# A change to a kernel

A Trainium2 kernel in raw Bass. Each change is traced through the code before it is run; then its result is given, and at the end why.

## The inputs

From the reference program:

~~~python
kernel_name = 'mk_flamingo_gated_d1_seqx_r8_4a3878'
~~~

The reference program's inputs, by name, type and shape:

~~~text
x: float32 [16, 128, 128]
ctx_1024: float32 [16, 128, 128]
g_xattn: float32 [1]
g_ffn: float32 [1]
L0_xattn_Wq: float32 [128, 128]
L0_xattn_bq: float32 [128]
L0_xattn_Wk: float32 [128, 128]
L0_xattn_bk: float32 [128]
L0_xattn_Wv: float32 [128, 128]
L0_xattn_bv: float32 [128]
L0_xattn_Wo: float32 [128, 128]
L0_xattn_bo: float32 [128]
L0_ffn_gate_w: float32 [128, 8]
L0_ffn_gate_b: float32 [8]
L0_ffn_w1: float32 [8, 128, 512]
L0_ffn_b1: float32 [8, 512]
L0_ffn_w2: float32 [8, 512, 128]
L0_ffn_b2: float32 [8, 128]
~~~

## The kernel

This version passes the check below. Parts that the changes do not touch are left out, as marked.

~~~python
import numpy as np
import concourse.bass as bass
from concourse import mybir
from contextlib import ExitStack
SEQS, QLEN, D = 16, 128, 128
HEADS, HD = 16, 8
EXPERTS, HID = 8, 512
TOKENS = SEQS * QLEN
P = 128
CHUNK = 4
CT = CHUNK * QLEN
CHUNKS = SEQS // CHUNK
PAIRS = HEADS // 2
TERMS = 6
STACK = 2 * TERMS * HD
NPART = 3
VW = HD + 1
HC = HID // P
CAP = TOKENS + P
TILES = TOKENS // P + EXPERTS - 1
RW = 2 * D + 1
WROW = HID + HC * D + HC
EPS = 1e-5
Q_TERM = [0, 0, 0, 1, 1, 2]
K_TERM = [0, 1, 2, 0, 1, 0]
def build(nc, io):
    fp32, bf16 = mybir.dt.float32, mybir.dt.bfloat16
    i32, u32 = mybir.dt.int32, mybir.dt.uint32
    ALU, ACT, AX = mybir.AluOpType, mybir.ActivationFunctionType, mybir.AxisListType
    ds = bass.ds
    parts_dram = {n: nc.dram_tensor(f"{n}_parts_dram", [2, NPART, HD * PAIRS, TOKENS], bf16, kind="Internal").ap()
                  for n in "kq"}
    rows_dram = nc.dram_tensor("rows_dram", [EXPERTS * CAP + P, RW], fp32, kind="Internal").ap()
    with ExitStack() as ctx:
        def sb(name, shape, dt=fp32):
            return ctx.enter_context(nc.sbuf_tensor(name, shape, dt))
        def sem(name):
            return ctx.enter_context(nc.semaphore(name))
# ... lines 39 to 43 left out
        gates = sb("gates", [P, 2])
        identb = sb("identb", [P, P], bf16)
        before = sb("before", [P, P], bf16)
        onesb = sb("onesb", [P, P], bf16)
        eights = sb("eights", [P, EXPERTS])
        region = sb("region", [P, EXPERTS])
        upto = sb("upto", [P, EXPERTS, EXPERTS])
        tiles_no = sb("tiles_no", [P, TILES])
        token_no = sb("token_no", [P, SEQS], i32)
        spare = sb("spare", [P, RW])
# ... lines 54 to 60 left out
        eps = sb("eps", [P, 1])
        xn = sb("xn", [P, CHUNK, D])
        xnT = sb("xnT", [P, CT])
        proj = {n: sb(f"{n}_proj", [P, CT]) for n in "kq"}
        rest = sb("rest", [P, CT])
        part = {n: sb(f"{n}_part", [P, NPART, CT], bf16) for n in "kq"}
        qst = sb("qst", [STACK + 2, PAIRS, 2, TOKENS], bf16)
        kst = sb("kst", [STACK + 2, PAIRS, TOKENS], bf16)
        vall = sb("vall", [P, SEQS, HEADS, VW])
        vcur = [sb(f"vcur{u}", [P, HEADS, VW]) for u in range(2)]
        smax = [sb(f"smax{u}", [P, HEADS]) for u in range(2)]
        nmax = [sb(f"nmax{u}", [P, 2, HEADS], bf16) for u in range(2)]
        nmaxT = [sb(f"nmaxT{u}", [2 * HEADS, P], bf16) for u in range(2)]
# ... lines 74 to 92 left out
        ntiles, ends, adjust = (sb(n, [P, EXPERTS]) for n in ("ntiles", "ends", "adjust"))
        tab8 = sb("tab8", [P, EXPERTS, EXPERTS])
        past = sb("past", [P, TILES, EXPERTS])
        past2 = sb("past2", [P, TILES, EXPERTS])
        tile_e, tile_r = sb("tile_e", [P, TILES]), sb("tile_r", [P, TILES])
        tab = sb("tab", [1, 2 * TILES + EXPERTS], i32)
        R = 3
        wexp = [sb(f"wexp{u}", [P, WROW]) for u in range(R)]
        b2x = [sb(f"b2x{u}", [P, D]) for u in range(R)]
        rows = [sb(f"rows{u}", [P, RW]) for u in range(R)]
        rowsT = [sb(f"rowsT{u}", [P, P]) for u in range(R)]
        hidT = [sb(f"hidT{u}", [P, HC, P]) for u in range(R)]
        yb = sb("yb", [P, D])
        result = [x[:, u, :] for u in range(R)]
        bank = [ctx.enter_context(nc.psum_tensor(f"bank{i}", [P, CT], fp32)) for i in range(8)]
        s_w = sem("weights_loaded")
        s_xin = sem("x_loaded")
        s_cin = sem("ctx_loaded")
        s_gates = sem("gates_ready")
        s_zero = sem("stack_zeroed")
# ... lines 113 to 128 left out
        s_s1 = sem("score_quarters_ready")
# ... lines 130 to 134 left out
        s_s2 = sem("shifted_quarters_ready")
# ... lines 136 to 156 left out
        s_rank = sem("ranks_ready")
        s_routed = sem("routed_rows_ready")
        s_scat = sem("routed_rows_scattered")
        s_tab = sem("tile_table_ready")
        s_pad = sem("pads_stored")
        s_tile = [sem(f"tile_loaded_{u}") for u in range(R)]
        s_tt = sem("rows_transposed")
        s_ttc = sem("rowsT_ready")
        s_up = sem("hidden_ready")
        s_ra = sem("relu_by_act")
        s_rv = sem("relu_by_dve")
        s_down = sem("expert_out_ready")
        s_yb = sem("biased_out_ready")
        s_res = sem("result_ready")
        s_out = [sem(f"result_stored_{u}") for u in range(R)]
        class Order:
            def __init__(self, eng):
                self.eng, self.n, self.base = eng, 0, 0
            def after(self, ins):
                self.n += 1
                ins.then_inc(s_chain, 1)
                self.eng.wait_ge(s_chain, self.base + self.n)
            def loop(self, i, length, since):
                self.base, self.n = since + i * length, 0
        def wait(eng, s, value):
            if not (isinstance(value, int) and value <= 0):
                eng.wait_ge(s, value)
        class Item:
            def __init__(self, n, lag, ring, i=None):
                if i is None:
                    self.no = n - lag
                    self.u, self.lap = self.no % ring, self.no // ring
                else:
                    k = n - lag
                    self.no, self.u, self.lap = ring * i + k, k % ring, i + k // ring
        def pipeline(eng, items, first, ring, one_step):
            def straight(n):
                one_step(lambda lag: Item(n, lag, ring) if 0 <= n - lag < items else None)
            for n in range(first):
                straight(n)
            with eng.Fori(0, (items - first) // ring) as i:
                for k in range(ring):
                    one_step(lambda lag: Item(first + k, lag, ring, i))
            for n in range(items, items + first):
                straight(n)
        LAG_MT, LAG_S2, LAG_PV, LAG_OUT = 1, 2, 3, 4
        LAG_UP, LAG_DOWN = 1, 2
        QUARTERS = 4
        def attention(eng, one_step):
            pipeline(eng, SEQS, LAG_OUT, 2, one_step)
        def experts(eng, one_step):
            pipeline(eng, TILES, LAG_DOWN + R, R, one_step)
        def tok(b):
            return ds(b * QLEN, QLEN)
        WEIGHTS = (("wq", wq), ("wk", wk), ("wv", wv), ("wo", wo), ("ident", ident), ("bq", bq), ("bk", bk),
                   ("identb", identb), ("before", before), ("gate_w", gate_w), ("eights", eights),
                   ("region", region), ("tiles_no", tiles_no), ("token_no", token_no), ("spare", spare))
        ROWS = (("bv", bv), ("bo", bo), ("gate_b", gate_b))
        ALL_W = 16 * (len(WEIGHTS) + 1 + len(ROWS) + 2)
        LOADS = 2 * (TERMS + 3)
        block = ctx.enter_context(nc.Block())
        @block.sync
        def _(sp):
            for c in range(CHUNKS):
                wait(sp, s_xin, 16 * c)
                sp.dma_start(x[:, CHUNK * c:CHUNK * (c + 1), :], io["x"][:, CHUNK * c:CHUNK * (c + 1), :]).then_inc(s_xin, 16)
                if c == 0:
                    for name, dst in WEIGHTS[:9]:
                        sp.dma_start(dst[:, :], io[name]).then_inc(s_w, 16)
            for c in range(CHUNKS):
                cols = ds(c * CT, CT)
                for n in "kq":
                    sp.wait_ge(s_part[n], c + 1)
                    for hp in range(2):
                        sp.dma_start(parts_dram[n][hp, :, :, cols].rearrange("s p t -> p s t"),
                                     part[n][64 * hp:64 * (hp + 1), :, :]).then_inc(s_store[n], 16)
                    sp.wait_ge(s_store[n], 32 * (c + 1))
                    if n == "q":
                        sp.wait_ge(s_zero, c + 1)
                    for hp in range(2):
                        src = parts_dram[n][hp].rearrange("s (d g) t -> (s d) g t", g=PAIRS)
                        row = hp * TERMS * HD
                        if n == "k":
                            for s0, parts in ((0, 3), (3, 2), (5, 1)):
                                sp.dma_start(kst[row + s0 * HD:row + (s0 + parts) * HD, :, cols],
                                             src[0:parts * HD, :, cols]).then_inc(s_stack, 16)
                        else:
                            for s, k in enumerate(Q_TERM):
                                sp.dma_start(qst[row + s * HD:row + (s + 1) * HD, :, hp, cols],
                                             src[k * HD:(k + 1) * HD, :, cols]).then_inc(s_stack, 16)
                sp.wait_ge(s_stack, 16 * LOADS * (c + 1))
                sp.sem_inc(s_seq, CHUNK)
            def one_step(item):
                if m := item(LAG_MT):
                    sp.wait_ge(s_mtc, m.no + 1)
                    sp.dma_start(qst[STACK:STACK + 2, :, :, tok(m.no)].rearrange("s g h t -> s (g h) t"),
                                 nmaxT[m.u][:, :]).then_inc(s_mrow[m.u], 16)
            attention(sp, one_step)
            sp.wait_ge(s_tab, 1)
            for e in range(EXPERTS):
                first = sp.value_load(tab[0:1, 2 * TILES + e:2 * TILES + e + 1], min_val=0, max_val=EXPERTS * CAP)
                sp.dma_start(rows_dram[ds(first, P), :], spare[:, :]).then_inc(s_pad, 16)
            sp.wait_ge(s_pad, 16 * EXPERTS)
            sp.wait_ge(s_spare, 16)
            sp.wait_ge(s_scat, 16 * SEQS)
            def load(item):
                if t := item(0):
                    e = sp.value_load(tab[0:1, ds(t.no, 1)], min_val=0, max_val=EXPERTS - 1)
                    first = sp.value_load(tab[0:1, ds(t.no + TILES, 1)], min_val=0, max_val=EXPERTS * CAP)
                    wait(sp, s_out[t.u], 16 * t.lap)
                    sp.dma_start(rows[t.u][:, :], rows_dram[ds(first, P), :]).then_inc(s_tile[t.u], 16)
                    sp.dma_start(wexp[t.u][:, :], io["wexp"][ds(e * P, P), :]).then_inc(s_tile[t.u], 16)
                    sp.dma_start(b2x[t.u][:, :], io["b2"][ds(e, 1), :].to_broadcast([P, D])).then_inc(s_tile[t.u], 16)
            experts(sp, load)
        @block.gpsimd
        def _(pool):
            u32z = qst[0:STACK, :, :, :].bitcast(u32)
            for c in range(CHUNKS):
                nc.gpsimd.memset(u32z[:, :, :, c * CT // 2:(c + 1) * CT // 2], 0).then_inc(s_zero, 1)
            pool.wait_ge(s_w, ALL_W)
            pool.dma_start(rows_dram[EXPERTS * CAP:EXPERTS * CAP + P, :], spare[:, :]).then_inc(s_spare, 16)
            for c in range(CHUNKS):
                pool.wait_ge(s_routed, c + 1)
                for t in range(CHUNK):
                    pool.indirect_dma_start(rows_dram, bass.IndirectOffsetOnAxis(ap=rowpos[:, t:t + 1], axis=0),
                                            routed[:, t, :], None).then_inc(s_scat, 16)
            for t in range(TILES):
                pool.wait_ge(s_res, t + 1)
                pool.indirect_dma_start(io["out"], bass.IndirectOffsetOnAxis(
                    ap=rows[t % R][:, 2 * D:RW].bitcast(u32), axis=0), result[t % R], None,
                    bounds_check=TOKENS - 1, oob_is_err=False).then_inc(s_out[t % R], 16)
            for u in range(R):
                pool.wait_ge(s_out[u], 16 * len(range(u, TILES, R)))
        @block.scalar
        def _(act):
            act.dma_start(ctxT[:, :], io["ctxT"]).then_inc(s_cin, 16)
            for name, dst in WEIGHTS[9:]:
                act.dma_start(dst[:, :], io[name]).then_inc(s_w, 16)
            act.dma_start(upto[:, :, :].rearrange("p a b -> p (a b)"), io["upto"]).then_inc(s_w, 16)
            for name, dst in ROWS:
                act.dma_start(dst[:, :], io[name].to_broadcast([P, dst.shape[1]])).then_inc(s_w, 16)
            for k, name in enumerate(("g_xattn", "g_ffn")):
                act.dma_start(gate_in[:, k:k + 1], io[name].to_broadcast([P, 1])).then_inc(s_w, 16)
            act.wait_ge(s_w, ALL_W)
            nc.scalar.activation(gates[:, :], gate_in[:, :], ACT.Tanh).then_inc(s_gates, 1)
            act.wait_ge(s_ones, 1)
            with act.Fori(0, CHUNKS) as c:
                act.wait_ge(s_var, c + 1)
                nc.scalar.activation(std[:, :], mv[:, :, 1], ACT.Sqrt, bias=eps[:, :]).then_inc(s_std, 1)
                act.wait_ge(s_xt, c + 1)
                act.wait_ge(s_proj["q"], c)
                nc.scalar.activation(xnT[:, :], bank[0][:, :], ACT.Copy).then_inc(s_xtc, 1)
                for n, b_, bias in (("k", 1, bk), ("q", 2, bq)):
                    act.wait_ge(s_proj[n], c + 1)
# ... lines 311 to 314 left out
            def one_step(item):
                if m := item(LAG_MT):
                    act.wait_ge(s_mt, m.no + 1)
                    wait(act, s_mrow[m.u], 16 * m.lap)
                    nc.scalar.activation(nmaxT[m.u][:, :], bank[6][0:2 * HEADS, 0:P // 2].bitcast(bf16), ACT.Copy)\
                      .then_inc(s_mtc, 1)
                for h in range(2):
                    if s := item(LAG_S2):
                        if h == 0:
                            wait(act, s_pv, s.no - 1)
                        for t in (2 * h, 2 * h + 1):
                            act.wait_ge(s_s2, QUARTERS * s.no + t + 1)
                            nc.scalar.activation(probs[s.u][:, 4 * t:4 * t + 4, :].rearrange("p h q -> p (h q)"),
                                                 bank[2 + t % 2][:, :], ACT.Exp, scale=HD ** -0.5).then_inc(s_exp, 1)
                    if h == 0 and (o := item(LAG_OUT)):
                        act.wait_ge(s_ht, o.no + 1)
                        wait(act, s_wo, o.no)
                        nc.scalar.activation(headsT[:, :], bank[6][:, 128:256], ACT.Copy).then_inc(s_htc, 1)
                if v := item(LAG_PV):
                    act.wait_ge(s_pv, v.no + 1)
                    wait(act, s_ott, v.no - 1)
                    nc.scalar.activation(oT[v.u][:, :], bank[4][:, :], ACT.Copy).then_inc(s_ot, 1)
            attention(act, one_step)
            act.wait_ge(s_var2, 1)
            nc.scalar.activation(std2[:, :], mv2[:, :, 1], ACT.Sqrt, bias=eps[:, :]).then_inc(s_std2, 1)
            with act.Fori(0, CHUNKS) as c:
                act.wait_ge(s_rxt, c + 1)
                act.wait_ge(s_gate, c)
                nc.scalar.activation(xnT[:, :], bank[0][:, :], ACT.Copy).then_inc(s_rxtc, 1)
                act.wait_ge(s_shift, c + 1)
                nc.scalar.activation(escore[:, :, :].rearrange("p t e -> p (t e)"),
                                     logit[:, :, :].rearrange("p t e -> p (t e)"), ACT.Exp).then_inc(s_gexp, 1)
            def expert_step(item):
                if t := item(0):
                    act.wait_ge(s_tt, t.no + 1)
                    wait(act, s_up, t.no - R + 1)
                    nc.scalar.activation(rowsT[t.u][:, :], bank[0][:, 0:P], ACT.Copy).then_inc(s_ttc, 1)
                if k := item(LAG_UP):
                    act.wait_ge(s_up, k.no + 1)
                    wait(act, s_down, k.no - R + 1)
                    for c in range(2):
                        bias = wexp[k.u][:, HID + HC * D + c:HID + HC * D + c + 1]
                        ins = nc.scalar.activation(hidT[k.u][:, c, :], bank[1 + k.u][:, c * P:(c + 1) * P], ACT.Relu,
                                                   bias=bias)
                    ins.then_inc(s_ra, 1)
            experts(act, expert_step)
        @block.vector
        def _(dve):
            order = Order(dve)
            V = nc.vector
# ... lines 365 to 372 left out
            L_PREP = 6
            for c in range(CHUNKS):
# ... lines 375 to 389 left out
                for n in "kq":
# ... lines 391 to 396 left out
                    order.after(V.tensor_copy(part[n][:, 1, :], rest[:, :]))
                    V.tensor_tensor(part[n][:, 2, :], rest[:, :], part[n][:, 1, :], ALU.subtract).then_inc(s_part[n], 1)
            assert order.n == L_PREP
            order.base, order.n = L_PREP * CHUNKS, 0
            dve.wait_ge(s_gates, 1)
            for c in range(CHUNKS):
                dve.wait_ge(s_v, c + 1)
                V.tensor_tensor(vall[:, CHUNK * c:CHUNK * (c + 1), :, 0:HD],
                                bank[4 + c][:, :].rearrange("p (b h d) -> p b h d", b=CHUNK, h=HEADS),
                                bv[:, :].rearrange("p (h d) -> p h d", h=HEADS).unsqueeze(1)
                                .to_broadcast([P, CHUNK, HEADS, HD]), ALU.add).then_inc(s_vc, 1)
            order.after(V.tensor_scalar(bo[:, :], bo[:, :], gates[:, 0:1], None, ALU.mult))
            order.after(V.tensor_tensor(x[:, :, :], x[:, :, :], bo[:, :].unsqueeze(1).to_broadcast([P, SEQS, D]), ALU.add))
            dve.wait_ge(s_vc, CHUNKS)
            V.memset(bank[4][:, :], 0.0).then_inc(s_vc, 1)
            def one_step(item):
                if v := item(LAG_PV):
                    wait(dve, s_pv, v.no - 1)
                    V.tensor_copy(vcur[v.u][:, :, :].rearrange("p h w -> p (h w)"),
                                  vall[:, ds(v.no, 1), :, :].rearrange("p b h w -> p (b h w)")).then_inc(s_vcur, 1)
                if o := item(LAG_OUT):
                    dve.wait_ge(s_ott, o.no + 1)
                    wide = bank[5][:, :].rearrange("p (h w) -> p h w", w=32)
                    V.reciprocal(rsum[:, :], wide[:, :, HD]).then_inc(s_rs, 1)
                    dve.wait_ge(s_rs, o.no + 1)
                    wait(dve, s_ht, o.no)
                    V.tensor_tensor(heads_out[:, :, :], wide[:, :, 0:HD],
                                    rsum[:, :].unsqueeze(2).to_broadcast([P, HEADS, HD]), ALU.mult).then_inc(s_norm, 1)
                for h in range(2):
                    if m := item(0):
                        for t in (2 * h, 2 * h + 1):
                            dve.wait_ge(s_s1, QUARTERS * m.no + t + 1)
                            V.reduce_max(smax[m.u][:, 4 * t:4 * t + 4],
                                         bank[t % 2][:, :].rearrange("p (h k) -> p h k", h=4), axis=AX.X).then_inc(s_mx, 1)
                    if h == 0 and o:
                        dve.wait_ge(s_wo, o.no + 1)
                        row = ds(o.no, 1)
                        V.scalar_tensor_tensor(out=x1[:, row, :].rearrange("p a d -> p (a d)"), in0=bank[7][:, 0:D],
                                               scalar=gates[:, 0:1], in1=x[:, row, :].rearrange("p a d -> p (a d)"),
                                               op0=ALU.mult, op1=ALU.add).then_inc(s_x1, 1)
                if m:
                    wait(dve, s_mt, m.no - 1)
                    dve.wait_ge(s_mx, QUARTERS * (m.no + 1))
                    V.tensor_scalar(nmax[m.u][:, 0, :], smax[m.u][:, :], -1.0, None, ALU.mult).then_inc(s_nh, 1)
                    dve.wait_ge(s_nh, m.no + 1)
                    V.scalar_tensor_tensor(out=nmax[m.u][:, 1, :], in0=smax[m.u][:, :], scalar=-1.0,
                                           in1=nmax[m.u][:, 0, :], op0=ALU.mult, op1=ALU.subtract).then_inc(s_nm, 1)
# ... lines 444 to 455 left out
            def wide4(a):
                return a[:, :].unsqueeze(2).to_broadcast(E8)
            def all4(a):
                return a[:, :].unsqueeze(1).to_broadcast(E8)
# ... lines 460 to 520 left out
            ET = [P, TILES, EXPERTS]
            order.after(V.tensor_scalar(adjust[:, :], ntiles[:, :], -float(P), float(CAP), ALU.mult, ALU.add))
            order.after(V.tensor_tensor(past[:, :, :], ends[:, :].unsqueeze(1).to_broadcast(ET),
                                        tiles_no[:, :].unsqueeze(2).to_broadcast(ET), ALU.is_le))
            order.after(V.reduce_sum(tile_e[:, :], past[:, :, :], axis=AX.X))
            order.after(V.tensor_tensor(past2[:, :, :], past[:, :, :], adjust[:, :].unsqueeze(1).to_broadcast(ET), ALU.mult))
            order.after(V.reduce_sum(tile_r[:, :], past2[:, :, :], axis=AX.X))
            order.after(V.scalar_tensor_tensor(out=tile_r[:, :], in0=tiles_no[:, :], scalar=float(P), in1=tile_r[:, :],
                                               op0=ALU.mult, op1=ALU.add))
            V.tensor_scalar(tab[:, 0:TILES], tile_e[0:1, :], float(EXPERTS - 1), None, ALU.min)
            V.tensor_scalar(tab[:, TILES:2 * TILES], tile_r[0:1, :], float(EXPERTS * CAP), None, ALU.min)
            V.tensor_tensor(tab[:, 2 * TILES:], region[0:1, :], count[0:1, :], ALU.add).then_inc(s_tab, 1)
            def expert_step(item):
                if k := item(LAG_UP):
                    dve.wait_ge(s_up, k.no + 1)
                    wait(dve, s_down, k.no - R + 1)
                    for c in range(2, HC):
                        bias = wexp[k.u][:, HID + HC * D + c:HID + HC * D + c + 1]
                        ins = V.tensor_scalar(hidT[k.u][:, c, :], bank[4 + k.u][:, (c - 2) * P:(c - 1) * P], bias, 0.0,
                                              ALU.add, ALU.max)
                    ins.then_inc(s_rv, 1)
                if d := item(LAG_DOWN):
                    dve.wait_ge(s_down, d.no + 1)
                    wait(dve, s_res, d.no)
                    V.tensor_tensor(yb[:, :], bank[7][:, 0:D], b2x[d.u][:, :], ALU.add).then_inc(s_yb, 1)
                    dve.wait_ge(s_yb, d.no + 1)
                    wait(dve, s_out[d.u], 16 * d.lap)
                    V.scalar_tensor_tensor(out=result[d.u], in0=yb[:, :], scalar=gates[:, 1:2],
                                           in1=rows[d.u][:, 0:D], op0=ALU.mult, op1=ALU.add).then_inc(s_res, 1)
            experts(dve, expert_step)
        @block.tensor
        def _(pe):
            M = nc.tensor.matmul
            pe.wait_ge(s_w, ALL_W)
# ... lines 555 to 561 left out
            with pe.Fori(0, CHUNKS) as c:
                pe.wait_ge(s_evac["k"], c)
                M(bank[1][:, :], wk[:, :], ctxT[:, ds(c * CT, CT)], start=True, stop=True).then_inc(s_proj["k"], 1)
                pe.wait_ge(s_xn, c + 1)
                for t in range(CHUNK):
# ... lines 567 to 569 left out
                pe.wait_ge(s_evac["q"], c)
                M(bank[2][:, :], wq[:, :], xnT[:, :], start=True, stop=True).then_inc(s_proj["q"], 1)
            pe.wait_ge(s_evac["q"], CHUNKS)
            pe.wait_ge(s_vc, CHUNKS + 1)
            def one_step(item):
                if m := item(LAG_MT):
                    pe.wait_ge(s_nm, m.no + 1)
                    wait(pe, s_htc, m.no - (LAG_OUT - LAG_MT))
                    wait(pe, s_mtc, m.no)
                    nc.tensor.transpose(bank[6][0:2 * HEADS, 0:P // 2].bitcast(bf16),
                                        nmax[m.u][:, :, :].rearrange("p s h -> p (s h)"), identb[:, :]).then_inc(s_mt, 1)
                s, o, q = item(LAG_S2), item(LAG_OUT), item(0)
                for h in range(2):
                    if s:
                        if h == 0:
                            pe.wait_ge(s_mrow[s.u], 16 * (s.lap + 1))
                        for t in (2 * h, 2 * h + 1):
                            wait(pe, s_exp, QUARTERS * s.no + t - 1)
                            for k in range(2):
                                g = 2 * t + k
                                ins = M(bank[2 + t % 2][:, 256 * k:256 * (k + 1)], kst[:, g, tok(s.no)],
                                        qst[:, g, :, tok(s.no)], start=True, stop=True)
                            ins.then_inc(s_s2, 1)
                    if o and h == 0:
                        pe.wait_ge(s_ot, o.no + 1)
                        wait(pe, s_norm, o.no)
                        for t in range(QUARTERS):
                            ins = nc.tensor.transpose(bank[5][:, t * P:(t + 1) * P], oT[o.u][:, t * P:(t + 1) * P], ident[:, :])
                        ins.then_inc(s_ott, 1)
                    if o and h == 1:
                        pe.wait_ge(s_htc, o.no + 1)
                        wait(pe, s_x1, o.no)
                        M(bank[7][:, 0:D], headsT[:, :], wo[:, :], start=True, stop=True).then_inc(s_wo, 1)
                    if q:
                        for t in (2 * h, 2 * h + 1):
                            if t == 0:
                                pe.wait_ge(s_seq, q.no + 1)
                            wait(pe, s_mx, QUARTERS * q.no + t - 1)
                            for k in range(4):
                                g, hp = 2 * t + k // 2, k % 2
                                ins = M(bank[t % 2][:, k * P:(k + 1) * P], qst[0:STACK, g, hp, tok(q.no)],
                                        kst[0:STACK, g, tok(q.no)], start=True, stop=True)
                            ins.then_inc(s_s1, 1)
                    if o and h == 0:
                        pe.wait_ge(s_norm, o.no + 1)
                        pe.wait_ge(s_mtc, o.no + LAG_OUT if not isinstance(o.no, int) else min(o.no + LAG_OUT, SEQS))
                        nc.tensor.transpose(bank[6][:, 128:256], heads_out[:, :, :].rearrange("p h d -> p (h d)"),
                                            ident[:, :]).then_inc(s_ht, 1)
                if v := item(LAG_PV):
                    pe.wait_ge(s_vcur, v.no + 1)
                    wait(pe, s_ot, v.no)
                    for t in range(QUARTERS):
                        pe.wait_ge(s_exp, QUARTERS * v.no + t + 1)
                        for j in range(4):
                            ins = M(bank[4][32 * j:32 * j + VW, t * P:(t + 1) * P], vcur[v.u][:, 4 * t + j, :],
                                    probs[v.u][:, 4 * t + j, :], start=True, stop=True)
                    ins.then_inc(s_pv, 1)
# ... lines 627 to 642 left out
                M(ranks, before[:, :], chosenb[:, :, :], start=True, stop=False)
                for t in range(CHUNK):
                    n = CHUNK - t
                    ins = M(ranks[:, t + 1:, :], onesb[:, :], chosenb[:, t:t + 1, :].to_broadcast([P, n, EXPERTS]),
                            start=False, stop=t == CHUNK - 1)
                ins.then_inc(s_rank, 1)
            def expert_step(item):
                if t := item(0):
                    pe.wait_ge(s_tile[t.u], 48 * (t.lap + 1))
                    wait(pe, s_ttc, t.no)
                    nc.tensor.transpose(bank[0][:, 0:P], rows[t.u][:, D:2 * D], ident[:, :]).then_inc(s_tt, 1)
                if k := item(LAG_UP):
                    pe.wait_ge(s_ttc, k.no + 1)
                    wait(pe, s_ra, k.no - R + 1)
                    wait(pe, s_rv, k.no - R + 1)
                    for c in range(HC):
                        out = bank[1 + k.u][:, c * P:(c + 1) * P] if c < 2 else bank[4 + k.u][:, (c - 2) * P:(c - 1) * P]
                        ins = M(out, wexp[k.u][:, c * P:(c + 1) * P], rowsT[k.u][:, :], start=True, stop=True)
                    ins.then_inc(s_up, 1)
                if d := item(LAG_DOWN):
                    pe.wait_ge(s_ra, d.no + 1)
                    pe.wait_ge(s_rv, d.no + 1)
                    wait(pe, s_yb, d.no)
                    for c in range(HC):
                        ins = M(bank[7][:, 0:D], hidT[d.u][:, c, :], wexp[d.u][:, HID + c * D:HID + (c + 1) * D],
                                start=c == 0, stop=c == HC - 1)
                    ins.then_inc(s_down, 1)
            experts(pe, expert_step)
def kernel(x, ctx_1024, g_xattn, g_ffn, L0_xattn_Wq, L0_xattn_bq, L0_xattn_Wk, L0_xattn_bk, L0_xattn_Wv, L0_xattn_bv,
           L0_xattn_Wo, L0_xattn_bo, L0_ffn_gate_w, L0_ffn_gate_b, L0_ffn_w1, L0_ffn_b1, L0_ffn_w2, L0_ffn_b2):
    import concourse.bacc as bacc
    from concourse.bass_utils import run_bass_kernel_spmd
    import ml_dtypes
    a = {k: np.asarray(v) for k, v in dict(
        x=x, ctx=ctx_1024, wq=L0_xattn_Wq, bq=L0_xattn_bq, wk=L0_xattn_Wk, bk=L0_xattn_bk, wv=L0_xattn_Wv,
        bv=L0_xattn_bv, wo=L0_xattn_Wo, bo=L0_xattn_bo, gw=L0_ffn_gate_w, gb=L0_ffn_gate_b, w1=L0_ffn_w1,
        b1=L0_ffn_b1, w2=L0_ffn_w2, b2=L0_ffn_b2, gx=g_xattn, gf=g_ffn).items()}
    def by_parity(w):
        return w.reshape(PAIRS, 2, HD, -1).transpose(1, 2, 0, 3).reshape(D, -1)
    f, e = np.float32, np.arange(EXPERTS)
    spare = np.zeros((P, RW), f)
    spare[:, 2 * D] = np.full(P, TOKENS, np.int32).view(f)
    arrays = {
        "x": a["x"].transpose(1, 0, 2), "ctxT": a["ctx"].transpose(2, 0, 1).reshape(D, TOKENS),
        "wq": by_parity(a["wq"]).T, "wk": by_parity(a["wk"]).T, "wv": a["wv"].T, "wo": a["wo"].T,
        "bq": by_parity(a["bq"]), "bk": by_parity(a["bk"]), "bv": a["bv"][None], "bo": a["bo"][None],
        "g_xattn": a["gx"][None], "g_ffn": a["gf"][None], "gate_w": a["gw"], "gate_b": a["gb"][None],
        "wexp": np.concatenate([a["w1"], a["w2"].reshape(EXPERTS, HC, P, D).transpose(0, 2, 1, 3).reshape(EXPERTS, P, HC * D),
                                a["b1"].reshape(EXPERTS, HC, P).transpose(0, 2, 1)], axis=2).reshape(EXPERTS * P, WROW),
        "b2": a["b2"],
        "ident": np.eye(P, dtype=f), "identb": np.eye(P, dtype=ml_dtypes.bfloat16),
        "before": np.triu(np.ones((P, P)), 1).astype(ml_dtypes.bfloat16),
        "eights": np.tile((EXPERTS - e).astype(f), (P, 1)), "region": np.tile((e * CAP).astype(f), (P, 1)),
        "upto": np.tile((e[None, :] <= e[:, None]).astype(f).reshape(1, -1), (P, 1)),
        "tiles_no": np.tile(np.arange(TILES, dtype=f), (P, 1)),
        "token_no": (np.arange(SEQS)[None, :] * P + np.arange(P)[:, None]).astype(np.int32),
        "spare": spare,
    }
    nc = bacc.Bacc("TRN2", target_bir_lowering=False, num_devices=1)
    io, feed = {}, {}
    for name, v in arrays.items():
        v = np.ascontiguousarray(v)
        feed[f"in_{name}"] = v
        io[name] = nc.dram_tensor(f"in_{name}", v.shape, mybir.dt.from_np(v.dtype), kind="ExternalInput").ap()
    io["out"] = nc.dram_tensor("out", [TOKENS, D], mybir.dt.float32, kind="ExternalOutput").ap()
    build(nc, io)
    r = run_bass_kernel_spmd(nc, [feed], core_ids=[0])
    return r.results[0]["out"].reshape(SEQS, QLEN, D)
~~~

## The check

Each version is built for the chip and then run in the instruction-level simulator with its race detector on. The run must end, and the outputs must be finite and agree with the reference within bounds. A version can fail by a data race, a semaphore race, a deadlock, NaN or inf, wrong values, a read of memory that it has not written, or a refusal by the build. The simulator fills memory that was never written with NaN and refuses most reads of bytes that still belong to an earlier tile.

## Change 1, to the kernel above

~~~diff
--- before.py
+++ after.py
@@ -64,7 +64,7 @@
         proj = {n: sb(f"{n}_proj", [P, CT]) for n in "kq"}
         rest = sb("rest", [P, CT])
         part = {n: sb(f"{n}_part", [P, NPART, CT], bf16) for n in "kq"}
-        qst = sb("qst", [STACK + 2, PAIRS, 2, TOKENS], bf16)
+        qst = sb("qst", [P, PAIRS, 2, TOKENS], bf16)
         kst = sb("kst", [STACK + 2, PAIRS, TOKENS], bf16)
         vall = sb("vall", [P, SEQS, HEADS, VW])
         vcur = [sb(f"vcur{u}", [P, HEADS, VW]) for u in range(2)]
@@ -96,14 +96,24 @@
         past2 = sb("past2", [P, TILES, EXPERTS])
         tile_e, tile_r = sb("tile_e", [P, TILES]), sb("tile_r", [P, TILES])
         tab = sb("tab", [1, 2 * TILES + EXPERTS], i32)
-        R = 3
-        wexp = [sb(f"wexp{u}", [P, WROW]) for u in range(R)]
-        b2x = [sb(f"b2x{u}", [P, D]) for u in range(R)]
-        rows = [sb(f"rows{u}", [P, RW]) for u in range(R)]
-        rowsT = [sb(f"rowsT{u}", [P, P]) for u in range(R)]
-        hidT = [sb(f"hidT{u}", [P, HC, P]) for u in range(R)]
-        yb = sb("yb", [P, D])
-        result = [x[:, u, :] for u in range(R)]
+        R = 4
+        space, used = qst[:, :, :, :].rearrange("p g h t -> p (g h t)").bitcast(fp32), [0]
+        def take(n):
+            used[0] += n
+            assert used[0] <= PAIRS * TOKENS
+            return space[:, used[0] - n:used[0]]
+        wexp = take(EXPERTS * WROW).rearrange("p (e w) -> p e w", e=EXPERTS)
+        w1cur = [take(HID + HC) for u in range(R)]
+        rows = [take(RW) for u in range(R)]
+        rowsT = [take(P) for u in range(R)]
+        hidT = [take(HC * P).rearrange("p (c t) -> p c t", c=HC) for u in range(R)]
+        result = [take(D) for u in range(R)]
+        tokens = [sb(f"tokens{u}", [P, 1], i32) for u in range(R)]
+        b2f, b2r = sb("b2f", [P, D]), sb("b2r", [P, D])
+        b2p = sb("b2p", [P, D], bf16)
+        b2m = sb("b2m", [P, D], bf16)
+        my_expert = sb("my_expert", [P, 1])
+        pick = sb("pick", [P, TILES], bf16)
         bank = [ctx.enter_context(nc.psum_tensor(f"bank{i}", [P, CT], fp32)) for i in range(8)]
         s_w = sem("weights_loaded")
         s_xin = sem("x_loaded")
@@ -160,13 +170,15 @@
         s_tab = sem("tile_table_ready")
         s_pad = sem("pads_stored")
         s_tile = [sem(f"tile_loaded_{u}") for u in range(R)]
+        s_wexp = sem("expert_weights_loaded")
+        s_w1 = sem("w1_in_place")
+        s_b2 = sem("b2_split")
         s_tt = sem("rows_transposed")
         s_ttc = sem("rowsT_ready")
         s_up = sem("hidden_ready")
         s_ra = sem("relu_by_act")
         s_rv = sem("relu_by_dve")
         s_down = sem("expert_out_ready")
-        s_yb = sem("biased_out_ready")
         s_res = sem("result_ready")
         s_out = [sem(f"result_stored_{u}") for u in range(R)]
         class Order:
@@ -185,10 +197,10 @@
             def __init__(self, n, lag, ring, i=None):
                 if i is None:
                     self.no = n - lag
-                    self.u, self.lap = self.no % ring, self.no // ring
+                    self.u, self.lap, self.no2 = self.no % ring, self.no // ring, self.no % 2
                 else:
                     k = n - lag
-                    self.no, self.u, self.lap = ring * i + k, k % ring, i + k // ring
+                    self.no, self.u, self.lap, self.no2 = ring * i + k, k % ring, i + k // ring, k % 2
         def pipeline(eng, items, first, ring, one_step):
             def straight(n):
                 one_step(lambda lag: Item(n, lag, ring) if 0 <= n - lag < items else None)
@@ -202,18 +214,24 @@
         LAG_MT, LAG_S2, LAG_PV, LAG_OUT = 1, 2, 3, 4
         LAG_UP, LAG_DOWN = 1, 2
         QUARTERS = 4
+        EXPERTS_FIRST = 7
+        assert (TILES - EXPERTS_FIRST) % R == 0 and EXPERTS_FIRST >= LAG_DOWN + R - 1
         def attention(eng, one_step):
             pipeline(eng, SEQS, LAG_OUT, 2, one_step)
         def experts(eng, one_step):
-            pipeline(eng, TILES, LAG_DOWN + R, R, one_step)
+            pipeline(eng, TILES, EXPERTS_FIRST, R, one_step)
         def tok(b):
             return ds(b * QLEN, QLEN)
         WEIGHTS = (("wq", wq), ("wk", wk), ("wv", wv), ("wo", wo), ("ident", ident), ("bq", bq), ("bk", bk),
                    ("identb", identb), ("before", before), ("gate_w", gate_w), ("eights", eights),
-                   ("region", region), ("tiles_no", tiles_no), ("token_no", token_no), ("spare", spare))
+                   ("region", region), ("b2f", b2f), ("my_expert", my_expert), ("tiles_no", tiles_no), ("token_no", token_no), ("spare", spare))
         ROWS = (("bv", bv), ("bo", bo), ("gate_b", gate_b))
         ALL_W = 16 * (len(WEIGHTS) + 1 + len(ROWS) + 2)
         LOADS = 2 * (TERMS + 3)
+        def pads(eng, parity):
+            for e in range(parity, EXPERTS, 2):
+                first = eng.value_load(tab[0:1, 2 * TILES + e:2 * TILES + e + 1], min_val=0, max_val=EXPERTS * CAP)
+                eng.dma_start(rows_dram[ds(first, P), :], spare[:, :]).then_inc(s_pad, 16)
         block = ctx.enter_context(nc.Block())
         @block.sync
         def _(sp):
@@ -252,21 +270,20 @@
                     sp.dma_start(qst[STACK:STACK + 2, :, :, tok(m.no)].rearrange("s g h t -> s (g h) t"),
                                  nmaxT[m.u][:, :]).then_inc(s_mrow[m.u], 16)
             attention(sp, one_step)
+            sp.wait_ge(s_s1, QUARTERS * SEQS)
+            sp.wait_ge(s_s2, QUARTERS * SEQS)
+            for e in range(EXPERTS):
+                sp.dma_start(wexp[:, e, :], io["wexp"][e * P:(e + 1) * P, :]).then_inc(s_wexp, 16)
             sp.wait_ge(s_tab, 1)
-            for e in range(EXPERTS):
-                first = sp.value_load(tab[0:1, 2 * TILES + e:2 * TILES + e + 1], min_val=0, max_val=EXPERTS * CAP)
-                sp.dma_start(rows_dram[ds(first, P), :], spare[:, :]).then_inc(s_pad, 16)
+            pads(sp, 0)
             sp.wait_ge(s_pad, 16 * EXPERTS)
             sp.wait_ge(s_spare, 16)
             sp.wait_ge(s_scat, 16 * SEQS)
             def load(item):
                 if t := item(0):
-                    e = sp.value_load(tab[0:1, ds(t.no, 1)], min_val=0, max_val=EXPERTS - 1)
                     first = sp.value_load(tab[0:1, ds(t.no + TILES, 1)], min_val=0, max_val=EXPERTS * CAP)
-                    wait(sp, s_out[t.u], 16 * t.lap)
-                    sp.dma_start(rows[t.u][:, :], rows_dram[ds(first, P), :]).then_inc(s_tile[t.u], 16)
-                    sp.dma_start(wexp[t.u][:, :], io["wexp"][ds(e * P, P), :]).then_inc(s_tile[t.u], 16)
-                    sp.dma_start(b2x[t.u][:, :], io["b2"][ds(e, 1), :].to_broadcast([P, D])).then_inc(s_tile[t.u], 16)
+                    wait(sp, s_res, t.no - R + 1)
+                    sp.dma_start(rows[t.u], rows_dram[ds(first, P), :]).then_inc(s_tile[t.u], 16)
             experts(sp, load)
         @block.gpsimd
         def _(pool):
@@ -283,7 +300,7 @@
             for t in range(TILES):
                 pool.wait_ge(s_res, t + 1)
                 pool.indirect_dma_start(io["out"], bass.IndirectOffsetOnAxis(
-                    ap=rows[t % R][:, 2 * D:RW].bitcast(u32), axis=0), result[t % R], None,
+                    ap=tokens[t % R][:, :].bitcast(u32), axis=0), result[t % R], None,
                     bounds_check=TOKENS - 1, oob_is_err=False).then_inc(s_out[t % R], 16)
             for u in range(R):
                 pool.wait_ge(s_out[u], 16 * len(range(u, TILES, R)))
@@ -344,18 +361,19 @@
                 act.wait_ge(s_shift, c + 1)
                 nc.scalar.activation(escore[:, :, :].rearrange("p t e -> p (t e)"),
                                      logit[:, :, :].rearrange("p t e -> p (t e)"), ACT.Exp).then_inc(s_gexp, 1)
+            act.wait_ge(s_tab, 1)
+            pads(act, 1)
             def expert_step(item):
                 if t := item(0):
                     act.wait_ge(s_tt, t.no + 1)
                     wait(act, s_up, t.no - R + 1)
-                    nc.scalar.activation(rowsT[t.u][:, :], bank[0][:, 0:P], ACT.Copy).then_inc(s_ttc, 1)
+                    nc.scalar.activation(rowsT[t.u], bank[0][:, 0:P], ACT.Copy).then_inc(s_ttc, 1)
                 if k := item(LAG_UP):
                     act.wait_ge(s_up, k.no + 1)
                     wait(act, s_down, k.no - R + 1)
                     for c in range(2):
-                        bias = wexp[k.u][:, HID + HC * D + c:HID + HC * D + c + 1]
-                        ins = nc.scalar.activation(hidT[k.u][:, c, :], bank[1 + k.u][:, c * P:(c + 1) * P], ACT.Relu,
-                                                   bias=bias)
+                        ins = nc.scalar.activation(hidT[k.u][:, c, :], bank[1 + k.no2][:, c * P:(c + 1) * P], ACT.Relu,
+                                                   bias=w1cur[k.u][:, HID + c:HID + c + 1])
                     ins.then_inc(s_ra, 1)
             experts(act, expert_step)
         @block.vector
@@ -409,6 +427,12 @@
             order.after(V.tensor_tensor(x[:, :, :], x[:, :, :], bo[:, :].unsqueeze(1).to_broadcast([P, SEQS, D]), ALU.add))
             dve.wait_ge(s_vc, CHUNKS)
             V.memset(bank[4][:, :], 0.0).then_inc(s_vc, 1)
+            parts3 = [slice(32 * k, 32 * k + EXPERTS) for k in range(NPART)]
+            order.after(V.tensor_copy(b2p[:, :], b2f[:, :]))
+            order.after(V.tensor_tensor(b2r[:, :], b2f[:, :], b2p[:, :], ALU.subtract))
+            order.after(V.tensor_copy(b2m[:, :], b2r[:, :]))
+            V.tensor_copy(b2p[parts3[1], :], b2m[parts3[1], :])
+            V.tensor_tensor(b2p[parts3[2], :], b2r[parts3[2], :], b2m[parts3[2], :], ALU.subtract).then_inc(s_b2, 1)
             def one_step(item):
                 if v := item(LAG_PV):
                     wait(dve, s_pv, v.no - 1)
@@ -527,25 +551,30 @@
             order.after(V.reduce_sum(tile_r[:, :], past2[:, :, :], axis=AX.X))
             order.after(V.scalar_tensor_tensor(out=tile_r[:, :], in0=tiles_no[:, :], scalar=float(P), in1=tile_r[:, :],
                                                op0=ALU.mult, op1=ALU.add))
+            order.after(V.tensor_scalar(tile_e[:, :], tile_e[:, :], float(EXPERTS - 1), None, ALU.min))
+            V.tensor_scalar(pick[:, :], tile_e[:, :], my_expert[:, :], None, ALU.is_equal)
             V.tensor_scalar(tab[:, 0:TILES], tile_e[0:1, :], float(EXPERTS - 1), None, ALU.min)
             V.tensor_scalar(tab[:, TILES:2 * TILES], tile_r[0:1, :], float(EXPERTS * CAP), None, ALU.min)
             V.tensor_tensor(tab[:, 2 * TILES:], region[0:1, :], count[0:1, :], ALU.add).then_inc(s_tab, 1)
+            dve.wait_ge(s_wexp, 16 * EXPERTS)
             def expert_step(item):
+                if t := item(0):
+                    e = dve.value_load(tab[0:1, ds(t.no, 1)], min_val=0, max_val=EXPERTS - 1)
+                    wait(dve, s_down, t.no - R + 1)
+                    wait(dve, s_rv, t.no - R + 1)
+                    V.tensor_copy(w1cur[t.u], wexp[:, ds(e, 1), HC * D:WROW].rearrange("p a w -> p (a w)")).then_inc(s_w1, 1)
                 if k := item(LAG_UP):
                     dve.wait_ge(s_up, k.no + 1)
-                    wait(dve, s_down, k.no - R + 1)
+                    dve.wait_ge(s_w1, k.no + 1)
                     for c in range(2, HC):
-                        bias = wexp[k.u][:, HID + HC * D + c:HID + HC * D + c + 1]
-                        ins = V.tensor_scalar(hidT[k.u][:, c, :], bank[4 + k.u][:, (c - 2) * P:(c - 1) * P], bias, 0.0,
-                                              ALU.add, ALU.max)
+                        ins = V.tensor_scalar(hidT[k.u][:, c, :], bank[3 + k.no2][:, (c - 2) * P:(c - 1) * P],
+                                              w1cur[k.u][:, HID + c:HID + c + 1], 0.0, ALU.add, ALU.max)
                     ins.then_inc(s_rv, 1)
                 if d := item(LAG_DOWN):
                     dve.wait_ge(s_down, d.no + 1)
-                    wait(dve, s_res, d.no)
-                    V.tensor_tensor(yb[:, :], bank[7][:, 0:D], b2x[d.u][:, :], ALU.add).then_inc(s_yb, 1)
-                    dve.wait_ge(s_yb, d.no + 1)
                     wait(dve, s_out[d.u], 16 * d.lap)
-                    V.scalar_tensor_tensor(out=result[d.u], in0=yb[:, :], scalar=gates[:, 1:2],
+                    V.tensor_copy(tokens[d.u][:, :], rows[d.u][:, 2 * D:RW].bitcast(i32))
+                    V.scalar_tensor_tensor(out=result[d.u], in0=bank[5 + d.no2][:, 0:D], scalar=gates[:, 1:2],
                                            in1=rows[d.u][:, 0:D], op0=ALU.mult, op1=ALU.add).then_inc(s_res, 1)
             experts(dve, expert_step)
         @block.tensor
@@ -588,7 +617,7 @@
                             for k in range(2):
                                 g = 2 * t + k
                                 ins = M(bank[2 + t % 2][:, 256 * k:256 * (k + 1)], kst[:, g, tok(s.no)],
-                                        qst[:, g, :, tok(s.no)], start=True, stop=True)
+                                        qst[0:STACK + 2, g, :, tok(s.no)], start=True, stop=True)
                             ins.then_inc(s_s2, 1)
                     if o and h == 0:
                         pe.wait_ge(s_ot, o.no + 1)
@@ -646,26 +675,33 @@
                     ins = M(ranks[:, t + 1:, :], onesb[:, :], chosenb[:, t:t + 1, :].to_broadcast([P, n, EXPERTS]),
                             start=False, stop=t == CHUNK - 1)
                 ins.then_inc(s_rank, 1)
+            pe.wait_ge(s_tab, 1)
+            pe.wait_ge(s_wexp, 16 * EXPERTS)
+            pe.wait_ge(s_b2, 1)
             def expert_step(item):
                 if t := item(0):
-                    pe.wait_ge(s_tile[t.u], 48 * (t.lap + 1))
+                    pe.wait_ge(s_tile[t.u], 16 * (t.lap + 1))
                     wait(pe, s_ttc, t.no)
                     nc.tensor.transpose(bank[0][:, 0:P], rows[t.u][:, D:2 * D], ident[:, :]).then_inc(s_tt, 1)
                 if k := item(LAG_UP):
                     pe.wait_ge(s_ttc, k.no + 1)
-                    wait(pe, s_ra, k.no - R + 1)
-                    wait(pe, s_rv, k.no - R + 1)
+                    pe.wait_ge(s_w1, k.no + 1)
+                    wait(pe, s_ra, k.no - 1)
+                    wait(pe, s_rv, k.no - 1)
                     for c in range(HC):
-                        out = bank[1 + k.u][:, c * P:(c + 1) * P] if c < 2 else bank[4 + k.u][:, (c - 2) * P:(c - 1) * P]
-                        ins = M(out, wexp[k.u][:, c * P:(c + 1) * P], rowsT[k.u][:, :], start=True, stop=True)
+                        out = bank[(1 if c < 2 else 3) + k.no2][:, c % 2 * P:(c % 2 + 1) * P]
+                        ins = M(out, w1cur[k.u][:, c * P:(c + 1) * P], rowsT[k.u], start=True, stop=True)
                     ins.then_inc(s_up, 1)
                 if d := item(LAG_DOWN):
+                    e = pe.value_load(tab[0:1, ds(d.no, 1)], min_val=0, max_val=EXPERTS - 1)
+                    wait(pe, s_res, d.no - 1)
+                    out = bank[5 + d.no2][:, 0:D]
+                    M(out, pick[:, ds(d.no, 1)].to_broadcast([P, P]), b2p[:, :], start=True, stop=False)
                     pe.wait_ge(s_ra, d.no + 1)
                     pe.wait_ge(s_rv, d.no + 1)
-                    wait(pe, s_yb, d.no)
                     for c in range(HC):
-                        ins = M(bank[7][:, 0:D], hidT[d.u][:, c, :], wexp[d.u][:, HID + c * D:HID + (c + 1) * D],
-                                start=c == 0, stop=c == HC - 1)
+                        ins = M(out, hidT[d.u][:, c, :], wexp[:, ds(e, 1), c * D:(c + 1) * D].rearrange("p a d -> p (a d)"),
+                                start=False, stop=c == HC - 1)
                     ins.then_inc(s_down, 1)
             experts(pe, expert_step)
 def kernel(x, ctx_1024, g_xattn, g_ffn, L0_xattn_Wq, L0_xattn_bq, L0_xattn_Wk, L0_xattn_bk, L0_xattn_Wv, L0_xattn_bv,
@@ -682,14 +718,17 @@
     f, e = np.float32, np.arange(EXPERTS)
     spare = np.zeros((P, RW), f)
     spare[:, 2 * D] = np.full(P, TOKENS, np.int32).view(f)
+    b2f, mine = np.zeros((P, D), f), np.full((P, 1), -1, f)
+    for k in range(NPART):
+        b2f[32 * k:32 * k + EXPERTS], mine[32 * k:32 * k + EXPERTS, 0] = a["b2"], e
     arrays = {
         "x": a["x"].transpose(1, 0, 2), "ctxT": a["ctx"].transpose(2, 0, 1).reshape(D, TOKENS),
         "wq": by_parity(a["wq"]).T, "wk": by_parity(a["wk"]).T, "wv": a["wv"].T, "wo": a["wo"].T,
         "bq": by_parity(a["bq"]), "bk": by_parity(a["bk"]), "bv": a["bv"][None], "bo": a["bo"][None],
         "g_xattn": a["gx"][None], "g_ffn": a["gf"][None], "gate_w": a["gw"], "gate_b": a["gb"][None],
-        "wexp": np.concatenate([a["w1"], a["w2"].reshape(EXPERTS, HC, P, D).transpose(0, 2, 1, 3).reshape(EXPERTS, P, HC * D),
+        "wexp": np.concatenate([a["w2"].reshape(EXPERTS, HC, P, D).transpose(0, 2, 1, 3).reshape(EXPERTS, P, HC * D), a["w1"],
                                 a["b1"].reshape(EXPERTS, HC, P).transpose(0, 2, 1)], axis=2).reshape(EXPERTS * P, WROW),
-        "b2": a["b2"],
+        "b2f": b2f, "my_expert": mine,
         "ident": np.eye(P, dtype=f), "identb": np.eye(P, dtype=ml_dtypes.bfloat16),
         "before": np.triu(np.ones((P, P)), 1).astype(ml_dtypes.bfloat16),
         "eights": np.tile((EXPERTS - e).astype(f), (P, 1)), "region": np.tile((e * CAP).astype(f), (P, 1)),
~~~

### Trace

1. Hunks in order.
 - `qst` grows from 98 to 128 partitions.
 - `R` goes from 3 to 4. `wexp`, `w1cur`, `rows`, `rowsT`, `hidT`, `result` become pieces of `qst`'s bytes (`take`). New tensors: `tokens`, `b2f`, `b2r`, `b2p`, `b2m`, `my_expert`, `pick`.
 - Semaphores `s_wexp`, `s_w1`, `s_b2` are added; `s_yb` goes.
 - `Item` gains `no2`; `EXPERTS_FIRST = 7`; `WEIGHTS` gains two names; `pads` is split by parity.
 - SP loads all experts once, then only `rows` per tile. Pool scatters by `tokens`.
 - ACT stores the odd pads and uses `bank[1 + no2]`.
 - DVE splits b2, makes `pick`, copies `w1cur` by a loaded expert number, and uses `bank[3 + no2]` and `bank[5 + no2]`.
 - PE adds the bias by a matmul and reads w2 at a loaded index.
 - Host: w2 before w1 in `wexp`; `b2f` and `my_expert` are built.

2. Space inside `qst`. A partition holds 8*2*2048 bf16 = 65536 B = 16384 fp32. Taken: 8*1028 = 8224, w1cur 4*516 = 2064 (10288), rows 4*257 = 1028 (11316), rowsT 512 (11828), hidT 2048 (13876), result 512 (14388). That is under 16384, so the assert holds. About 25 KB of separate tensors leave SBUF, and the new ones are small.

3. Can the new tenants overwrite live `qst` data? SP waits `s_s1` and `s_s2` at 64 before `sp.dma_start(wexp[:, e, :], ...)`. These cover all score matmuls, the only printed readers. The max rows reach `qst` by DMAs that PE awaits through `s_mrow` before its `s_s2` matmuls; the stack loads and memset precede `s_seq`. DVE writes `w1cur` only after `s_wexp` at 128, which follows SP's waits. `rows` is written by SP's DMAs behind the same waits, and the other pieces follow `s_tile` or later signals. The aliasing is closed.

4. Pipeline counts. TILES = 16+8-1 = 23 and (23-7)/4 = 4 trips. Straight n = 0..6, loop n = 7+4i+k up to 22, tail n = 23..29. In the loop `no = 4*i + k`, slot k % 4 and parity k % 2 both agree because the ring is even. The smallest in-loop item is 5 at lag 2, so its `lap` of i + 5//4 is right.

5. PSUM reuse. Up for tile k writes banks 1/2 and 3/4 by parity after `wait(pe, s_ra, k.no - 1)` and the same on `s_rv`: for k = 2 that is 1, so tile 0 was read. Down for d waits `s_res` at d-1, so tile d-2 has left `bank[5 + no2]`. Bank 0 waits `s_ttc`. Earlier phases end before `pe.wait_ge(s_tab, 1)`, which follows DVE's routing and attention work. No two engines meet in one bank here.

6. SBUF rings. `rows` for t waits `s_res` at t-3, so tile t-4 is finished. `rowsT` waits `s_up` at t-3. `w1cur` waits `s_down` and `s_rv` at t-3; `s_down` also implies ACT's read, since PE waited on `s_ra`. DVE's removed `s_down` wait for `hidT`: at step n, slot tile n-5 must be down, and the item(0) branch already awaited tile n-4. In the tail, n = 23 writes tile 22 and step 22 had awaited tile 18, the same slot. `tokens` and `result` wait `s_out`, which replaces the old direct read of `rows`.

7. Deadlock? DVE step n needs down of tile n-4, which PE does at its step n-2. That needs `s_rv` from DVE step n-3, `s_w1` for tile n-3 from step n-3, and rows for tile n-2, for which SP needs `s_res` at n-5, from DVE step n-4. Every dependence points to an earlier DVE step. No cycle.

8. Bias path. `b2p` gets hi, mid and lo at partitions 0, 32, 64; elsewhere `b2f` is zero. `pick` is 1 at the three rows whose `my_expert` equals the tile's expert. The product sums the three parts in fp32, with `start=True` on the bias matmul and `start=False` after it in the same group. The dependent steps of the split use `order.after`; its last write raises `s_b2`, which PE awaits. DVE reads `b2f` after `s_gates`, which follows ACT's `ALL_W`. Numbers are sound. The later lines that may rely on the `s_chain` base are left out.

9. Pads. `s_pad` still totals 8*16 = 128 and SP waits for the whole sum. Regions are disjoint: e*2176 + count + 127 stays inside region e. ACT waits on `s_tab` before `pads(act, 1)`. Closed.

10. Who orders each read of `tab`? SP: `sp.wait_ge(s_tab, 1)`. ACT: `act.wait_ge(s_tab, 1)`. PE: `pe.wait_ge(s_tab, 1)`. DVE is a new reader: `e = dve.value_load(tab[0:1, ds(t.no, 1)], ...)`. The lines before it are three `V.tensor_scalar`/`V.tensor_tensor` writes of `tab`, the last with `.then_inc(s_tab, 1)`, then only `dve.wait_ge(s_wexp, 16 * EXPERTS)`.

11. Does `s_wexp` imply `tab` is written? SP issues the eight loads before its own `sp.wait_ge(s_tab, 1)`, after only `s_s1` and `s_s2`. So `s_wexp` can be 128 while routing is still running, and it says nothing of `tab`.

12. Does being on one engine order it? The load into a register serves the instruction stream, and the write of `tab[:, 0:TILES]` is in the vector pipe. The Trainium skill's PSUM page says that the sequencer only waits for earlier instructions to be dispatched, not to complete, and its VectorE page says that a same-engine read after write is not safe without a semaphore. The last `order.after` covers the `tile_e` minimum, not the `tab` writes. The same change waits on `s_w1` for DVE's own copy, so the kernel treats such hazards as needing waits. For n = 0 the first action is this load, as the lag items are None and `s_down`/`s_rv` waits come after it. Nothing closes the pair.

13. Weighing. The unordered pair is structural: DVE's `tab` write against DVE's `value_load`, on every schedule without a wait between. A stale value would also pick a wrong expert or an out-of-range index, but the missing order is met first. Steps 2 to 9 close. The forecast is a data race on `tab`; what remains uncertain is whether the builder's `value_load` drains its engine, which no printed line shows.

Verdict before the run: it fails with a data race (chance of passing: 19 in 100).

### Result

The version read memory that it had not written, or went out of bounds.

~~~text
RuntimeError: Attempt to read data for sbuf tensor tab (id: 89) accessed memory that's uninitialized
~~~

## Trying a fix

Steps 10 to 12 found it: `dve.value_load(tab[0:1, ds(t.no, 1)], ...)` has no wait on `s_tab`. The message's tensor `tab` (id 89) fits: the load ran before `tab[:, 0:TILES]` was written, so it met uninitialized memory. A completion wait must come before it.

~~~diff
--- before.py
+++ after.py
@@ -557,4 +557,5 @@
             V.tensor_scalar(tab[:, TILES:2 * TILES], tile_r[0:1, :], float(EXPERTS * CAP), None, ALU.min)
             V.tensor_tensor(tab[:, 2 * TILES:], region[0:1, :], count[0:1, :], ALU.add).then_inc(s_tab, 1)
+            dve.wait_ge(s_tab, 1)
             dve.wait_ge(s_wexp, 16 * EXPERTS)
             def expert_step(item):
~~~

`s_tab` is raised by the last of the three `tab` writes, so DVE's first load now follows all of them. The other readers already wait for it. DVE raises it before waiting, so no cycle arises, and no count or space changes. What remains is a fault that the early stop hid, such as in the register-indexed `w1cur` copy, the bias matmul or the reuse of `qst`; recounting their waits shows no gap. Chance of passing: 88 in 100.

The patched version passed the check.

The run confirms the cause and the one-line patch; it was not run on a chip. The patch cures the fault: `s_tab` rises on the last of the three `tab` writes, and DVE now waits for it before its first load. It takes back nothing of the change. The printed loads of `tab` on SP, ACT and PE already follow such a wait, so no other place needs mending.

## Why change 1 failed

The deciding rule is from the Trainium skill's PSUM and VectorE pages: the sequencer waits only for earlier instructions to be dispatched, and a register load of what the same engine's datapath has just written needs a wait or an explicit drain. Before the change only SP loaded from `tab` in the printed lines, after its own `sp.wait_ge(s_tab, 1)`. A chip would be exposed to the same early load, with leftover bytes of `tab` taken as the expert number and the wrong w1 selected (not run).

The trace in hindsight. Steps 10 to 12 reached the right pair, and the patched version adds its wait exactly there. Step 13 went wrong in the class: "the missing order is met first" assumed that the race detector would speak before the read itself. Nothing in the printed code had written `tab` before these three instructions, and the check lists a read of unwritten memory as a failure of its own, apart from a data race.

Step 13 also left open whether `value_load` drains its engine; the result shows that it did not protect this read.

To carry over. When a change makes an engine load a register from a table that the same engine's datapath has just written, look for a wait before the load that shows the write has completed, such as one on the semaphore that the last write raises. If the table has had no earlier contents, the simulator may report an unwritten read rather than a race.
